# A change to a kernel

A Trainium2 kernel in raw Bass for eight cores. Each change is traced through the code before it is run; then its result is given, and at the end why.

## The inputs

From the reference program:

~~~python
kernel_name = 'mk_macaron_d1_jaxref_1024_1c3033'
def setup_inputs(seed: int = 0):
    np.random.seed(seed)
    _w = jnp.asarray
    def _L0_attn_setup():
        import jax, jax.numpy as jnp
        import numpy as np
        D_MODEL = 1024
        N_HEADS = 16
        D_HEAD = D_MODEL // N_HEADS
        SEQ = 4096
        BATCH = 1
        key = jax.random.key(seed)
        kx, kq, kk, kv, ko = jax.random.split(key, 5)
        scale = (1.0 / D_MODEL) ** 0.5
        return {'x': jax.random.normal(kx, (BATCH, SEQ, D_MODEL), dtype=jnp.float32), 'W_Q': jax.random.normal(kq, (D_MODEL, D_MODEL), dtype=jnp.float32) * scale, 'W_K': jax.random.normal(kk, (D_MODEL, D_MODEL), dtype=jnp.float32) * scale, 'W_V': jax.random.normal(kv, (D_MODEL, D_MODEL), dtype=jnp.float32) * scale, 'W_o': jax.random.normal(ko, (D_MODEL, D_MODEL), dtype=jnp.float32) * scale}
    _L0_attn_in = _L0_attn_setup()
    def _L0_ffn_setup():
        import jax, jax.numpy as jnp
        import numpy as np
        B, S, D, E = (4, 4096, 1024, 8)
        key = jax.random.key(seed)
        k1, k2, k3, k4, k5 = jax.random.split(key, 5)
        scale = 1.0 / np.sqrt(D)
        return {'x': jax.random.normal(k1, (B, S, D), dtype=jnp.float32), 'Wg': jax.random.normal(k2, (D, D), dtype=jnp.float32) * scale, 'bg': jnp.zeros((D,), dtype=jnp.float32), 'We': jax.random.normal(k3, (E, D, D), dtype=jnp.float32) * scale, 'be': jnp.zeros((E, D), dtype=jnp.float32)}
    _L0_ffn_in = _L0_ffn_setup()
    _d = {
        "L0_attn_x": _L0_attn_in["x"],
        "L0_attn_W_Q": _L0_attn_in["W_Q"],
        "L0_attn_W_K": _L0_attn_in["W_K"],
        "L0_attn_W_V": _L0_attn_in["W_V"],
        "L0_attn_W_o": _L0_attn_in["W_o"],
        "L0_ffn_Wg": _L0_ffn_in["Wg"],
        "L0_ffn_bg": _L0_ffn_in["bg"],
        "L0_ffn_We": _L0_ffn_in["We"],
        "L0_ffn_be": _L0_ffn_in["be"],
    }
    _x0 = _d["L0_attn_x"]
    _d["L0_attn_x"] = jax.random.normal(jax.random.fold_in(jax.random.key(seed), 1), (4, 4096, 1024), dtype=_x0.dtype)
    del _x0
    return _d
~~~

## The kernel

This version passes the check below. Parts that the changes do not touch are left out, as marked.

~~~python
import contextlib
import numpy as np
import concourse.bass as bass
import concourse.mybir as mybir
from concourse.bass_utils import run_bass_kernel_spmd
from concourse.bass_core_rust import IndirectOffsetOnAxis
F32 = mybir.dt.float32
BF16 = mybir.dt.bfloat16
F16 = mybir.dt.float16
U32 = mybir.dt.uint32
AX = mybir.AxisListType.X
AF = mybir.ActivationFunctionType
ALU = mybir.AluOpType
B, S, D, H, DH, E = 4, 4096, 1024, 16, 64, 8
NT = S // 128
NOWN = NT // 2
EXP_SHIFT = 20.0
LN_EPS = 1e-5
NEG_BIG = -1e30
SKIP = 65536
X_SCALE = 1024.0
W_TOP = 16384.0
def build_masks(role):
    k = np.arange(128)[:, None]
    q = np.arange(128)[None, :]
    tri = np.where(k > q, NEG_BIG, 0.0)
    blk = np.full((128, 128), NEG_BIG if role == 0 else 0.0)
    return np.ascontiguousarray(np.concatenate([tri, blk], axis=1).astype(np.float32))
class Program:
    def __init__(self, nc):
        self.nc = nc
        self.parts = []
        self.sems = []
        self.end = nc.alloc_semaphore("phase_end")
        self.clear = nc.alloc_semaphore("phase_clear")
    def sem(self, name):
        s = self.nc.alloc_semaphore(name)
        self.sems.append(s)
        return s
    def phase(self, sp, pe, act, dve, pool):
        self.parts.append((sp, pe, act, dve, pool, self.sems))
        for s in self.sems:
            self.nc.release_semaphore(s)
        self.sems = []
    def run(self, e, which):
        for i, part in enumerate(self.parts):
            part[which](e)
            e.drain().then_inc(self.end, 1)
            e.wait_ge(self.end, 5 * (i + 1))
            if which == 4:
                for s in part[5]:
                    e.sem_clear(s)
                e.drain().then_inc(self.clear, 1)
            e.wait_ge(self.clear, i + 1)
def build_program():
    nc = bass.Bass("TRN2", target_bir_lowering=False)
    def din(name, shape):
        return nc.dram_tensor(name, shape, F32, kind="ExternalInput").ap()
    def scratch(name, shape, dt=F32):
        return nc.dram_tensor(name, shape, dt, kind="Internal").ap()
# ... lines 61 to 70 left out
    out_d = nc.dram_tensor("out_d", [NOWN * 128, D], F32, kind="ExternalOutput").ap()
# ... lines 72 to 80 left out
    def const(name, a):
        return nc.inline_tensor(np.ascontiguousarray(a, dtype=np.float32), name=name).ap()
# ... lines 83 to 92 left out
    A = nc.alloc_sbuf_tensor
# ... lines 94 to 109 left out
    PS = [nc.alloc_psum_tensor(f"ps{i}", [128, 1024], F32) for i in range(4)]
# ... lines 111 to 113 left out
    def sem(name):
        return prog.sem(name)
    def sems(name, n):
        return [prog.sem(f"{name}{i}") for i in range(n)]
    def pool_sems(name, n):
        return [nc.alloc_semaphore(f"{name}{i}") for i in range(n)]
# ... lines 120 to 124 left out
        def sp(e):
            for sb, src in consts:
                e.dma_start(out=sb[:], in_=src).then_inc(s_cst, 16)
        def dve(e):
            e.wait_ge(s_cst, 16 * len(consts))
            e.tensor_copy(out=idb[:], in_=id32[:])
            e.tensor_copy(out=maskb[:], in_=maskf[:])
            e.memset(quarter[:, 0:32], 1.0)
            e.memset(quarter[:, 32:128], 0.0)
        def none(e):
            pass
        prog.phase(sp, none, none, dve, none)
    def phase_ffn(tag, src_d, dst_d, ntiles, split):
# ... lines 138 to 140 left out
        def T(name, shape, dt=F32):
            return fs.enter_context(nc.sbuf_tensor(tag + name, shape, dt))
# ... lines 143 to 156 left out
        exps = T("exps", [128, D], BF16)
        bns = [T(f"bns{i}", [128, 12]) for i in range(2)]
        mv = T("mv", [128, ntiles * 2])
        lnvar = T("lnvar", [128, ntiles])
        sume = T("sume", [128, ntiles])
        rec = T("rec", [128, ntiles])
        mx8 = [T(f"mx8{i}", [128, 8]) for i in range(2)]
        nmx = [T(f"nmx{i}", [128, 1]) for i in range(2)]
        mi8 = [T(f"mi8{i}", [128, 8], U32) for i in range(2)]
        eu = [T(f"eu{i}", [128, 1], U32) for i in range(2)]
        ef = [T(f"ef{i}", [128, 1]) for i in range(2)]
        oh = T("oh", [128, ntiles * 8])
        cnt = T("cnt", [128, (ntiles + 1) * 8])
        val = T("val", [128, ntiles * 4])
        cmp_e = T("cmpe", [128, 8 * ntiles])
        tl = T("tl", [128, 8])
        end = T("end", [128, 8])
        base = T("base", [128, 8])
        place = T("place", [128, ntiles * 8])
        slot = T("slot", [128, ntiles])
        ge = T("ge", [128, ntiles * (nb + 1)])
        toh = T("toh", [128, ntiles * nb])
        sdiv = T("sdiv", [128, ntiles])
        pmod = T("pmod", [128, ntiles])
        cmp_b = T("cmpb", [128, nb * 8])
        eb = T("eb", [128, nb])
        same = T("same", [128, nb])
        bsel = T("bsel", [128, nb])
        wsel = T("wsel", [128, nb])
        bidx = T("bidx", [128, nb], U32)
        widx = [T(f"widx{g}", [128, nb], U32) for g in range(4)]
        poh = [T(f"poh{i}", [128, 128]) for i in range(2)]
        tval = [T(f"tval{i}", [128, nb * 4]) for i in range(2)]
        gidx = T("gidx", [128, nb], U32)
        gfl = T("gfl", [128, nb])
        empty = T("empty", [128, nb])
        sfl = T("sfl", [128, nb])
        sidx = T("sidx", [128, nb], U32)
        stat = T("stat", [128, nb * 4])
        xg = [T(f"xg{i}", [128, D]) for i in range(4)]
        xe = [T(f"xe{i}", [128, D]) for i in range(2)]
        eh = [T(f"eh{i}", [128, D], BF16) for i in range(2)]
        el = [T(f"el{i}", [128, D], BF16) for i in range(2)]
        ho = [T(f"ho{i}", [128, D]) for i in range(2)]
        fs.close()
        def v3(t, b):
            return t[:].rearrange("p (a b) -> p a b", b=b)
        wst = [we[:, i * 4096:(i + 1) * 4096].bitcast(F32) for i in range(2)]
        wpt = [we[:, (2 + i) * 4096:(3 + i) * 4096] for i in range(2)]
        mv3, oh3, cnt3, val3 = v3(mv, 2), v3(oh, 8), v3(cnt, 8), v3(val, 4)
        toh3, ge3, stat3 = v3(toh, nb), v3(ge, nb + 1), v3(stat, 4)
        def g(name):
            return sem(tag + "_" + name)
        s_wg = sems(tag + "_wg", 4)
        s_x = sems(tag + "_x", 3)
        s_bn, s_ag, s_lv, s_rs, s_xn = g("bn"), g("ag"), g("lv"), g("rs"), g("xn")
        s_tp, s_xT, s_gm, s_lg, s_mx = g("tp"), g("xT"), g("gm"), g("lg"), g("mx")
        s_ng, s_mi, s_eu, s_ef, s_oh, s_c, s_se = [g(n) for n in ("ng", "mi", "eu", "ef", "oh", "c", "se")]
        s_rt, s_ro, s_wi, s_po, s_tv, s_om, s_gi = [g(n) for n in ("rt", "ro", "wi", "po", "tv", "om", "gi")]
        e_x, e_w = pool_sems(tag + "_ex", 4), pool_sems(tag + "_ew", 4)
        e_b, e_sc = pool_sems(tag + "_eb", 1)[0], pool_sems(tag + "_esc", 2)
        wg32 = we[:].bitcast(F32)
        s_xl, s_mr = g("xl"), g("mr")
        s_am, s_a1, s_at, s_tp1, s_tb, s_ws = [g(n) for n in ("am", "a1", "at", "tp1", "tb", "ws")]
        s_gh, s_gl, s_gs = g("gh"), g("gl"), g("gs")
        w_in = sems(tag + "_win", 2)
        w_hi, w_lo = g("whi"), g("wlo")
        w_out = pool_sems(tag + "_wout", 2) if split else None
        e_xl = g("exl")
        e_xn, e_tp, e_xT, e_mm, e_ad, e_rl, e_fi = [g("e" + n) for n in ("xn", "tp", "xT", "mm", "ad",
                                                                          "rl", "fi")]
        def sp(e):
            def x_load(t):
                if t >= 3:
                    e.wait_ge(s_xn, t - 2)
                e.dma_start(out=xt[t % 3][:], in_=src_d[t * 128:(t + 1) * 128, :]).then_inc(s_x[t % 3], 16)
            def w_load(j):
                if j >= 2:
                    e.wait_ge(w_lo, j - 1)
                e.dma_start(out=wst[j % 2], in_=we_rows[j * 128:(j + 1) * 128, :]).then_inc(w_in[j % 2], 16)
            x_load(0)
            for q in range(4):
                if split:
                    e.dma_start(out=wg32[:, q * 2048:(q + 1) * 2048].rearrange("p (c d) -> p c d", c=2),
                                in_=wg_in[q * 256:(q + 1) * 256, :].rearrange(
                                    "(c p) d -> p c d", p=128)).then_inc(s_wg[q], 16)
                else:
                    e.dma_start(out=wg[:, q * 4096:(q + 1) * 4096],
                                in_=wgp_d[:, q * 4096:(q + 1) * 4096]).then_inc(s_wg[q], 16)
            if split:
                x_load(1)
                x_load(2)
                e.wait_ge(s_gl, 4)
                e.dma_start(out=wgp_d, in_=wg[:]).then_inc(s_gs, 16)
            for t in range(1, ntiles):
                if t >= 3 or not split:
                    x_load(t)
                if split:
                    w_load(t - 1)
            if split:
                w_load(ntiles - 1)
                e.wait_ge(s_gs, 16)
        def pe(e):
            def gate_transposes(t):
                e.wait_ge(s_xn, t + 1)
                if t >= 2:
                    e.wait_ge(s_xl, t - 1)
                for c in range(8):
                    ins = e.transpose(out=PS[t % 2][:, c * 128:(c + 1) * 128],
                                      in_=xln[t % 2][:, c * 128:(c + 1) * 128], identity=id32[:])
                ins.then_inc(s_tp, 1)
            def gate_logits(t):
                e.wait_ge(s_xl, t + 1)
                if t >= 2:
                    e.wait_ge(s_lg, t - 1)
                for c in range(8):
                    if t == 0 and c % 2 == 0:
                        if split:
                            e.wait_ge(s_gl, c // 2 + 1)
                        else:
                            e.wait_ge(s_wg[c // 2], 16)
                    for n in range(2):
                        o = PS[2 + t % 2][:, n * 512:(n + 1) * 512]
                        h, l = xh[t % 2][:, c * 128:(c + 1) * 128], xl[t % 2][:, c * 128:(c + 1) * 128]
                        at = (c // 2) * 4096 + (c % 2) * 1024 + n * 512
                        wh, wl = wg[:, at:at + 512], wg[:, at + 2048:at + 2560]
                        e.matmul(o, h, wh, start=(c == 0), stop=False)
                        e.matmul(o, h, wl, start=False, stop=False)
                        ins = e.matmul(o, l, wh, start=False, stop=(c == 7))
                ins.then_inc(s_gm, 1)
            def greatest():
                e.wait_ge(s_a1, 1)
                e.transpose(out=PS[3][0:1, 0:128], in_=amax1[:], identity=id32[:]).then_inc(s_at, 1)
                e.wait_ge(s_tp1, 1)
                e.matmul(PS[3][:, 512:513], ones128[0:1, :], top1[:], start=True, stop=True).then_inc(s_tb, 1)
            def route():
                e.wait_ge(s_c, ntiles + 1)
                e.wait_ge(s_xl, ntiles)
                e.matmul(PS[0][:, 512:520], ones128[:], cnt3[:, ntiles, :], start=True, stop=True)
                e.matmul(PS[0][:, 0:ntiles * 8], before128[:], oh[:], start=True, stop=False)
                e.matmul(PS[0][:, 0:ntiles * 8], ones128[:], cnt[:, 0:ntiles * 8], start=False,
                         stop=True).then_inc(s_rt, 1)
                for t in range(ntiles):
                    e.wait_ge(s_po, t + 1)
                    e.wait_ge(s_tv, t + 1)
                    e.matmul(PS[1][:, 0:nb * 4], poh[t % 2][:], tval[t % 2][:], start=(t == 0),
                             stop=(t == ntiles - 1)).then_inc(s_om, 1)
            def tile_transposes(s):
                e.wait_ge(e_xn, s + 1)
                if s == 0:
                    e.wait_ge(s_ro, 1)
                if s == 1:
                    e.wait_ge(s_gi, 1)
                if s >= 2:
                    e.wait_ge(e_xl, s - 1)
                for c in range(8):
                    ins = e.transpose(out=PS[s % 2][:, c * 128:(c + 1) * 128],
                                      in_=xe[s % 2][:, c * 128:(c + 1) * 128], identity=id32[:])
                ins.then_inc(e_tp, 1)
            def tile_products(s):
                e.wait_ge(e_xl, s + 1)
                if s < 2:
                    e.wait_ge(s_lg, ntiles)
                else:
                    e.wait_ge(e_rl, s - 1)
                for q in range(4):
                    e.wait_ge(e_w[q], 16 * (s + 1))
                    for c in (2 * q, 2 * q + 1):
                        for n in range(2):
                            o = PS[2 + s % 2][:, n * 512:(n + 1) * 512]
                            xh = eh[s % 2][:, c * 128:(c + 1) * 128]
                            xl = el[s % 2][:, c * 128:(c + 1) * 128]
                            at = q * 4096 + (c % 2) * 1024 + n * 512
                            wh, wl = we[:, at:at + 512], we[:, at + 2048:at + 2560]
                            e.matmul(o, xh, wh, start=(c == 0), stop=False)
                            e.matmul(o, xh, wl, start=False, stop=False)
                            ins = e.matmul(o, xl, wh, start=False, stop=(c == 7))
                    ins.then_inc(e_mm, 1)
            gate_transposes(0)
            if split:
                greatest()
            for t in range(ntiles):
                if t + 1 < ntiles:
                    gate_transposes(t + 1)
                gate_logits(t)
            route()
            tile_transposes(0)
            for s in range(nb):
                if s + 1 < nb:
                    tile_transposes(s + 1)
                tile_products(s)
        def act(e):
            def deviation(t):
                e.wait_ge(s_ag, t + 1)
                e.activation(out=lnvar[:, t:t + 1], in_=mv[:, 2 * t + 1:2 * t + 2], func=AF.Ln,
                             bias=eps_ap).then_inc(s_lv, 1)
                e.wait_ge(s_lv, t + 1)
                e.activation(out=val3[:, t, 3:4], in_=lnvar[:, t:t + 1], func=AF.Exp,
                             scale=-0.5).then_inc(s_rs, 1)
                e.wait_ge(s_mr, t + 1)
                if t >= 2:
                    e.wait_ge(s_tp, t - 1)
                e.activation(out=xln[t % 2][:], in_=xt[t % 3][:], func=AF.Identity, bias=mrs[:, t:t + 1],
                             scale=val3[:, t, 3:4]).then_inc(s_xn, 1)
            def gate_copy(t):
                e.wait_ge(s_tp, t + 1)
                if t >= 2:
                    e.wait_ge(s_gm, t - 1)
                e.activation(out=xh[t % 2][:], in_=PS[t % 2][:], func=AF.Copy, scale=X_SCALE).then_inc(s_xT, 1)
            def gate_weight(q):
                e.wait_ge(s_ws, 1)
                e.activation(out=wg[:, q * 4096:q * 4096 + 2048], in_=wg32[:, q * 2048:(q + 1) * 2048],
                             func=AF.Copy, scale=wscale[:]).then_inc(s_gh, 1)
            def gate_exp(t):
                e.wait_ge(s_ng, t + 1)
                if t >= 1:
                    e.wait_ge(s_se, t)
                e.activation(out=exps[:], in_=lg[t % 2][:], func=AF.Exp, bias=nmx[t % 2][:],
                             accum_out=sume[:, t:t + 1]).then_inc(s_se, 1)
            def tile_copy(s):
                e.wait_ge(e_tp, s + 1)
                if s >= 2:
                    e.wait_ge(e_mm, 4 * (s - 1))
                e.activation(out=eh[s % 2][:], in_=PS[s % 2][:], func=AF.Copy).then_inc(e_xT, 1)
            def tile_relu(s):
                e.wait_ge(e_ad, s + 1)
                if s >= 2:
                    e.wait_ge(e_sc[s % 2], 16 * (s // 2))
                e.activation(out=ho[s % 2][:], in_=PS[2 + s % 2][:], func=AF.Relu,
                             scale=stat3[:, s, 1:2]).then_inc(e_rl, 1)
            def weight_high(j):
                e.wait_ge(w_in[j % 2], 16 * (j // 2 + 1))
                if j >= 2:
                    e.wait_ge(w_out[j % 2], 16 * (j // 2))
                e.activation(out=wpt[j % 2][:, 0:2048], in_=wst[j % 2], func=AF.Copy).then_inc(w_hi, 1)
            deviation(0)
            deviation(1)
            gate_copy(0)
            if split:
                for q in range(4):
                    gate_weight(q)
            for t in range(ntiles):
                if t + 2 < ntiles:
                    deviation(t + 2)
                if t + 1 < ntiles:
                    gate_copy(t + 1)
                if split:
                    weight_high(t)
                gate_exp(t)
            tile_copy(0)
            for s in range(nb):
                if s + 1 < nb:
                    tile_copy(s + 1)
                tile_relu(s)
        def dve(e):
            def gate_norm(t):
                b = t % 2
                e.wait_ge(s_x[t % 3], 16 * (t // 3 + 1))
                if t >= 2:
                    e.wait_ge(s_ag, t - 1)
                e.bn_stats(out=bns[b][:, 0:6], in_=xt[t % 3][:, 0:512])
                e.bn_stats(out=bns[b][:, 6:12], in_=xt[t % 3][:, 512:1024]).then_inc(s_bn, 1)
                e.wait_ge(s_bn, t + 1)
                e.bn_aggr(out=mv[:, 2 * t:2 * t + 2], in_=bns[b][:]).then_inc(s_ag, 1)
                e.wait_ge(s_rs, t + 1)
                e.scalar_tensor_tensor(out=mrs[:, t:t + 1], in0=mv[:, 2 * t:2 * t + 1], scalar=-1.0,
                                       in1=val3[:, t, 3:4], op0=ALU.mult, op1=ALU.mult).then_inc(s_mr, 1)
            def gate_low(t):
                b = t % 2
                e.wait_ge(s_xT, t + 1)
                if t >= 2:
                    e.wait_ge(s_gm, t - 1)
                e.scalar_tensor_tensor(out=xl[b][:], in0=PS[b][:], scalar=X_SCALE, in1=xh[b][:],
                                       op0=ALU.mult, op1=ALU.subtract).then_inc(s_xl, 1)
            def gate_weight():
                for q in range(4):
                    e.wait_ge(s_wg[q], 16)
                    e.tensor_reduce(out=amax[:, q:q + 1], in_=wg32[:, q * 2048:(q + 1) * 2048], axis=AX,
                                    op=ALU.max, apply_absolute_value=True).then_inc(s_am, 1)
                e.wait_ge(s_am, 4)
                e.tensor_reduce(out=amax1[:], in_=amax[:], axis=AX, op=ALU.max).then_inc(s_a1, 1)
                e.wait_ge(s_at, 1)
                e.tensor_reduce(out=top1[:], in_=PS[3][0:1, 0:128], axis=AX, op=ALU.max).then_inc(s_tp1, 1)
                e.wait_ge(s_tb, 1)
                e.tensor_scalar_max(out=topr[:], in0=PS[3][:, 512:513], scalar1=1e-30).then_inc(s_am, 1)
                e.wait_ge(s_am, 5)
                e.tensor_scalar_mul(out=wback[:], in0=topr[:], scalar1=1.0 / (W_TOP * X_SCALE))
                e.reciprocal(out=wscale[:], in_=topr[:]).then_inc(s_am, 1)
                e.wait_ge(s_am, 6)
                e.tensor_scalar_mul(out=wscale[:], in0=wscale[:], scalar1=W_TOP).then_inc(s_ws, 1)
                e.wait_ge(s_ws, 1)
                for q in range(4):
                    e.wait_ge(s_gh, q + 1)
                    e.scalar_tensor_tensor(out=wg[:, q * 4096 + 2048:(q + 1) * 4096],
                                           in0=wg32[:, q * 2048:(q + 1) * 2048], scalar=wscale[:],
                                           in1=wg[:, q * 4096:q * 4096 + 2048], op0=ALU.mult,
                                           op1=ALU.subtract).then_inc(s_gl, 1)
            def gate_choice(t):
                b = t % 2
                e.wait_ge(s_gm, t + 1)
                if t >= 2:
                    e.wait_ge(s_se, t - 1)
                    e.wait_ge(s_mi, t - 1)
                e.scalar_tensor_tensor(out=lg[b][:], in0=PS[2 + b][:], scalar=wback[:], in1=bg_sb[:],
                                       op0=ALU.mult, op1=ALU.add).then_inc(s_lg, 1)
                e.wait_ge(s_lg, t + 1)
                e.max(out=mx8[b][:], in_=lg[b][:]).then_inc(s_mx, 1)
                e.wait_ge(s_mx, t + 1)
                e.tensor_scalar_mul(out=nmx[b][:], in0=mx8[b][:, 0:1], scalar1=-1.0).then_inc(s_ng, 1)
                if t >= 2:
                    e.wait_ge(s_eu, t - 1)
                e.max_index(out=mi8[b][:], in_max=mx8[b][:], in_values=lg[b][:]).then_inc(s_mi, 1)
                e.wait_ge(s_mi, t + 1)
                if t >= 2:
                    e.wait_ge(s_ef, t - 1)
                e.tensor_single_scalar(out=eu[b][:], in_=mi8[b][:, 0:1], scalar=E - 1,
                                       op=ALU.bitwise_and).then_inc(s_eu, 1)
                e.wait_ge(s_eu, t + 1)
                if t >= 2:
                    e.wait_ge(s_oh, t - 1)
                e.tensor_copy(out=ef[b][:], in_=eu[b][:]).then_inc(s_ef, 1)
                e.wait_ge(s_ef, t + 1)
                e.tensor_single_scalar(out=oh3[:, t, :], in_=iota_s[:, 0:8], scalar=ef[b][:],
                                       op=ALU.is_equal).then_inc(s_oh, 1)
                e.wait_ge(s_oh, t + 1)
                e.wait_ge(s_c, t + 1)
                e.tensor_add(out=cnt3[:, t + 1, :], in0=cnt3[:, t, :], in1=oh3[:, t, :]).then_inc(s_c, 1)
            def route():
                e.wait_ge(s_se, ntiles)
                e.tensor_copy(out=val3[:, :, 0], in_=tokno[:, 0:ntiles])
                e.tensor_copy(out=val3[:, :, 2], in_=mv3[:, :, 0])
                e.reciprocal(out=rec[:], in_=sume[:]).then_inc(s_ro, 1)
                e.wait_ge(s_rt, 1)
                e.tensor_tensor(out=v3(cmp_e, ntiles),
                                in0=PS[0][:, 512:520].unsqueeze(2).broadcast_to([128, 8, ntiles]),
                                in1=steps[:, 0:ntiles].unsqueeze(1).broadcast_to([128, 8, ntiles]),
                                op=ALU.is_gt).then_inc(s_ro, 1)
                e.wait_ge(s_ro, 2)
                e.tensor_scalar_mul(out=val3[:, :, 1], in0=rec[:], scalar1=0.5)
                e.tensor_reduce(out=tl[:], in_=v3(cmp_e, ntiles), axis=AX, op=ALU.add).then_inc(s_ro, 1)
                e.wait_ge(s_ro, 3)
                e.tensor_tensor_scan(out=end[:], data0=tl[:], data1=tl[:], initial=0.0, op0=ALU.add,
                                     op1=ALU.bypass).then_inc(s_ro, 1)
                e.wait_ge(s_ro, 4)
                e.tensor_tensor(out=v3(cmp_b, 8), in0=end[:].unsqueeze(1).broadcast_to([128, nb, 8]),
                                in1=iota_s[:, 0:nb].unsqueeze(2).broadcast_to([128, nb, 8]), op=ALU.is_le)
# ... lines 503 to 509 left out
                e.tensor_tensor(out=same[:, 1:nb], in0=eb[:, 1:nb], in1=eb[:, 0:nb - 1],
                                op=ALU.is_equal).then_inc(s_ro, 1)
                e.wait_ge(s_ro, 8)
                e.scalar_tensor_tensor(out=bsel[:], in0=same[:], scalar=float(SKIP), in1=eb[:],
                                       op0=ALU.mult, op1=ALU.add).then_inc(s_ro, 1)
                e.wait_ge(s_ro, 9)
                e.tensor_copy(out=bidx[:], in_=bsel[:])
                e.tensor_scalar(out=wsel[:], in0=bsel[:], scalar1=512.0, scalar2=iota_p[:, 0:1],
                                op0=ALU.mult, op1=ALU.add).then_inc(s_ro, 1)
                e.wait_ge(s_ro, 10)
                for q in range(4):
                    ins = e.tensor_scalar_add(out=widx[q][:], in0=wsel[:], scalar1=128.0 * q)
                ins.then_inc(s_wi, 1)
                e.scalar_tensor_tensor(out=v3(place, 8),
                                       in0=base[:].unsqueeze(1).broadcast_to([128, ntiles, 8]),
                                       scalar=128.0,
                                       in1=PS[0][:, 0:ntiles * 8].rearrange("p (a b) -> p a b", b=8),
                                       op0=ALU.mult, op1=ALU.add).then_inc(s_ro, 1)
                e.wait_ge(s_ro, 11)
                e.tensor_mul(out=place[:], in0=place[:], in1=oh[:]).then_inc(s_ro, 1)
                e.wait_ge(s_ro, 12)
                e.tensor_reduce(out=slot[:], in_=v3(place, 8), axis=AX, op=ALU.add).then_inc(s_ro, 1)
                e.wait_ge(s_ro, 13)
                e.tensor_tensor(out=ge3[:, :, 0:nb + 1],
                                in0=slot[:].unsqueeze(2).broadcast_to([128, ntiles, nb + 1]),
                                in1=steps[:, 0:nb + 1].unsqueeze(1).broadcast_to([128, ntiles, nb + 1]),
                                op=ALU.is_ge).then_inc(s_ro, 1)
                e.wait_ge(s_ro, 14)
                e.tensor_sub(out=toh3[:], in0=ge3[:, :, 0:nb], in1=ge3[:, :, 1:nb + 1])
                e.tensor_reduce(out=sdiv[:], in_=ge3[:, :, 1:nb + 1], axis=AX, op=ALU.add).then_inc(s_ro, 1)
                e.wait_ge(s_ro, 15)
                e.scalar_tensor_tensor(out=pmod[:], in0=sdiv[:], scalar=-128.0, in1=slot[:],
                                       op0=ALU.mult, op1=ALU.add).then_inc(s_ro, 1)
                e.wait_ge(s_ro, 16)
                for t in range(ntiles):
                    if t >= 2:
                        e.wait_ge(s_om, t - 1)
                    e.tensor_single_scalar(out=poh[t % 2][:], in_=iota_c[:], scalar=pmod[:, t:t + 1],
                                           op=ALU.is_equal).then_inc(s_po, 1)
                    e.tensor_tensor(out=v3(tval[t % 2], 4),
                                    in0=toh3[:, t, :].unsqueeze(2).broadcast_to([128, nb, 4]),
                                    in1=val3[:, t, :].unsqueeze(1).broadcast_to([128, nb, 4]),
                                    op=ALU.mult).then_inc(s_tv, 1)
                e.wait_ge(s_om, ntiles)
                e.tensor_copy(out=stat[:], in_=PS[1][:, 0:nb * 4]).then_inc(s_ro, 1)
                e.wait_ge(s_ro, 17)
                e.tensor_scalar(out=gfl[:], in0=stat3[:, :, 0], scalar1=-1.0, scalar2=0.0, op0=ALU.add,
                                op1=ALU.max)
                e.tensor_single_scalar(out=empty[:], in_=stat3[:, :, 0], scalar=0.0,
                                       op=ALU.is_equal).then_inc(s_ro, 1)
                e.wait_ge(s_ro, 18)
                e.tensor_copy(out=gidx[:], in_=gfl[:]).then_inc(s_gi, 1)
                e.tensor_scalar(out=sfl[:], in0=empty[:], scalar1=float(SKIP), scalar2=-1.0,
                                op0=ALU.mult, op1=ALU.add).then_inc(s_ro, 1)
                e.wait_ge(s_ro, 19)
                e.tensor_add(out=sfl[:], in0=sfl[:], in1=stat3[:, :, 0]).then_inc(s_ro, 1)
                e.wait_ge(s_ro, 20)
                e.tensor_copy(out=sidx[:], in_=sfl[:]).then_inc(s_gi, 1)
            def tile_norm(s):
                e.wait_ge(e_x[s % 4], 16 * (s // 4 + 1))
                if s >= 2:
                    e.wait_ge(e_tp, s - 1)
                e.tensor_scalar(out=xe[s % 2][:], in0=xg[s % 4][:], scalar1=stat3[:, s, 2:3],
                                scalar2=stat3[:, s, 3:4], op0=ALU.subtract,
                                op1=ALU.mult).then_inc(e_xn, 1)
            def weight_low(j):
                e.wait_ge(w_hi, j + 1)
                e.tensor_sub(out=wpt[j % 2][:, 2048:4096], in0=wst[j % 2],
                             in1=wpt[j % 2][:, 0:2048]).then_inc(w_lo, 1)
            def tile_low(s):
                e.wait_ge(e_xT, s + 1)
                if s >= 2:
                    e.wait_ge(e_mm, 4 * (s - 1))
                e.tensor_sub(out=el[s % 2][:], in0=PS[s % 2][:], in1=eh[s % 2][:]).then_inc(e_xl, 1)
            def tile_sum(s):
                e.wait_ge(e_mm, 4 * (s + 1))
                e.wait_ge(e_b, 16 * (s + 1))
                e.tensor_add(out=PS[2 + s % 2][:], in0=PS[2 + s % 2][:], in1=beb[:]).then_inc(e_ad, 1)
                e.wait_ge(e_rl, s + 1)
                e.tensor_add(out=ho[s % 2][:], in0=ho[s % 2][:], in1=xg[s % 4][:]).then_inc(e_fi, 1)
            e.memset(cnt[:, 0:8], 0.0).then_inc(s_c, 1)
            gate_norm(0)
            gate_norm(1)
            gate_low(0)
            if split:
                gate_weight()
            for t in range(ntiles):
                if t + 2 < ntiles:
                    gate_norm(t + 2)
                if t + 1 < ntiles:
                    gate_low(t + 1)
                gate_choice(t)
                if split:
                    weight_low(t)
            route()
            tile_norm(0)
            tile_norm(1)
            tile_low(0)
            for s in range(nb):
                if s + 2 < nb:
                    tile_norm(s + 2)
                if s + 1 < nb:
                    tile_low(s + 1)
                tile_sum(s)
        def pool(e):
            def weights(s, q):
                if s >= 1:
                    e.wait_ge(e_mm, 4 * (s - 1) + q + 1)
                    e.wait_ge(e_w[q], 16 * s)
                e.indirect_dma_start(
                    out=we[:, q * 4096:(q + 1) * 4096], out_offset=None, in_=we_d,
                    in_offset=IndirectOffsetOnAxis(ap=widx[q][:, s:s + 1], axis=0),
                    bounds_check=last_row, oob_is_err=False).then_inc(e_w[q], 16)
            def bias(s):
                if s >= 1:
                    e.wait_ge(e_ad, s)
                e.indirect_dma_start(
                    out=beb[:], out_offset=None, in_=be_in,
                    in_offset=IndirectOffsetOnAxis(ap=bidx[:, s:s + 1], axis=0),
                    bounds_check=last_bias, oob_is_err=False).then_inc(e_b, 16)
            def rows(s):
                if s >= 4:
                    e.wait_ge(e_fi, s - 3)
                e.indirect_dma_start(
                    out=xg[s % 4][:], out_offset=None, in_=src_d,
                    in_offset=IndirectOffsetOnAxis(ap=gidx[:, s:s + 1], axis=0)).then_inc(e_x[s % 4], 16)
            def results(s):
                e.wait_ge(e_fi, s + 1)
                e.indirect_dma_start(
                    out=dst_d, out_offset=IndirectOffsetOnAxis(ap=sidx[:, s:s + 1], axis=0),
                    in_=ho[s % 2][:], in_offset=None, bounds_check=last_token,
                    oob_is_err=False).then_inc(e_sc[s % 2], 16)
            last_row, last_bias, last_token = [e.to_reg(n - 1) for n in (E * 512, E, ntok)]
            if split:
                for j in range(ntiles):
                    e.wait_ge(w_lo, j + 1)
                    e.dma_start(out=we_d[j * 128:(j + 1) * 128, :], in_=wpt[j % 2]).then_inc(w_out[j % 2], 16)
                for b in range(2):
                    e.wait_ge(w_out[b], 16 * (ntiles // 2))
            e.wait_ge(s_wi, 1)
            for q in range(4):
                weights(0, q)
            bias(0)
            e.wait_ge(s_gi, 1)
            for s in range(3):
                rows(s)
            e.wait_ge(s_gi, 2)
            for s in range(nb):
                if s + 1 < nb:
                    weights(s + 1, 0)
                    weights(s + 1, 1)
                if s >= 1:
                    results(s - 1)
                if s + 3 < nb:
                    rows(s + 3)
                if s + 1 < nb:
                    weights(s + 1, 2)
                    weights(s + 1, 3)
                    bias(s + 1)
            results(nb - 1)
            for b in range(2):
                e.wait_ge(e_sc[b], 16 * ((nb + 1 - b) // 2))
        prog.phase(sp, pe, act, dve, pool)
    def phase_kvq():
        fs = contextlib.ExitStack()
        def T(name, shape, dt=F32):
            return fs.enter_context(nc.sbuf_tensor("b" + name, shape, dt))
        names = ("wv", "wk", "wq")
        wh = {w: T(w + "h", [128, 8 * D], BF16) for w in names}
        wl = {w: T(w + "l", [128, 8 * D], BF16) for w in names}
        stage = T("stage", [128, 3 * 2048])
        vb = T("vb", [128, H * 512], BF16)
        xt = [T(f"xt{i}", [128, D]) for i in range(3)]
        xln = [T(f"xln{i}", [128, D]) for i in range(2)]
        xh = [T(f"xh{i}", [128, 4 * D], BF16) for i in range(2)]
# ... lines 685 to 703 left out
        def sp(e):
            def x_load(t):
                if t >= 3:
                    e.wait_ge(b_xn, t - 2)
                e.dma_start(out=xt[t % 3][:], in_=x1_d[t * 128:(t + 1) * 128, :]).then_inc(b_x[t % 3], 16)
            for t in range(3):
                x_load(t)
            for j, (w, q) in enumerate(chunks):
                if j == 3:
                    x_load(3)
                if j >= 3:
                    e.wait_ge(b_wl, j - 2)
# ... lines 716 to 719 left out
            for t in range(4, NT):
                x_load(t)
        def pe(e):
            def transposes(t):
                e.wait_ge(b_xn, t + 1)
                if t >= 1:
                    e.wait_ge(b_xl, t)
                for c in range(8):
                    ins = e.transpose(out=PS[0][:, c * 128:(c + 1) * 128],
                                      in_=xln[t % 2][:, c * 128:(c + 1) * 128], identity=id32[:])
                ins.then_inc(b_tp, 1)
            def values(t):
# ... lines 732 to 735 left out
                for n in range(2):
                    o = PS[1 + t % 2][:, n * 512:(n + 1) * 512]
                    for c in range(8):
                        if t == 0 and n == 0 and c % 2 == 0:
                            e.wait_ge(b_wl, c // 2 + 1)
                        h = xh[g % 2][:, i * 1024 + c * 128:i * 1024 + (c + 1) * 128]
# ... lines 742 to 764 left out
            for g in range(ng):
# ... lines 766 to 769 left out
                for c8 in range(8):
                    features(g, c8, "wk", 0)
                    if c8 % 2 == 1 and g + 1 < ng:
                        transposes(4 * (g + 1) + c8 // 2)
                if g == 0:
# ... lines 775 to 777 left out
        def act(e):
            def weight(j):
                w, q = chunks[j]
                e.wait_ge(b_st[j % 3], 16 * (j // 3 + 1))
                e.activation(out=wh[w][:, q * 2048:(q + 1) * 2048],
                             in_=stage[:, (j % 3) * 2048:(j % 3) * 2048 + 2048],
                             func=AF.Copy).then_inc(b_wh, 1)
            def deviation(t):
                e.wait_ge(b_ag, t + 1)
                e.activation(out=lnvar[:, t:t + 1], in_=mv[:, 2 * t + 1:2 * t + 2], func=AF.Ln,
                             bias=eps_ap).then_inc(b_lv, 1)
                e.wait_ge(b_lv, t + 1)
                e.activation(out=rs[:, t:t + 1], in_=lnvar[:, t:t + 1], func=AF.Exp,
                             scale=-0.5).then_inc(b_rs, 1)
            def x_high(t):
                g, i = t // 4, t % 4
                e.wait_ge(b_tp, t + 1)
                if g >= 2:
                    e.wait_ge(b_om, 16 * (g - 1))
                e.activation(out=xh[g % 2][:, i * 1024:(i + 1) * 1024], in_=PS[0][:],
                             func=AF.Copy).then_inc(b_xh, 1)
            def v_high(t):
                g, i = t // 4, t % 4
                e.wait_ge(b_vm, t + 1)
                if i == 0 and g >= 1:
                    e.wait_ge(b_vs, 16 * g)
                e.activation(out=vb4[:, :, i, 0:64],
                             in_=PS[1 + t % 2][:].rearrange("p (h c) -> p h c", c=64),
                             func=AF.Copy).then_inc(b_vh, 1)
            def out_high(g, c8, own):
                n = g * 16 + c8 + 8 * own
                e.wait_ge(b_om, n + 1)
                if c8 == 0 and g >= 1:
                    e.wait_ge(b_qs if own else b_ks, 32 * g)
                width = 256 if own else 512
                buf = qbh if own else kbh
                e.activation(out=buf[:, c8 * width:(c8 + 1) * width],
                             in_=PS[3][:, (n % 2) * 512:(n % 2) * 512 + width],
                             func=AF.Copy).then_inc(b_oh, 1)
            deviation(0)
            deviation(1)
            for t in range(4):
                x_high(t)
                weight(t)
                if t + 2 < 4:
                    deviation(t + 2)
            for g in range(ng):
                for i in range(4):
                    if g == 0:
                        weight(4 + 2 * i)
                        weight(5 + 2 * i)
                    if i == 3 and g + 1 < ng:
                        deviation(4 * (g + 1))
                    v_high(4 * g + i)
                for c8 in range(8):
                    if c8 % 2 == 1 and g + 1 < ng:
                        t = 4 * (g + 1) + c8 // 2
                        if c8 < 7:
                            deviation(t + 1)
                        out_high(g, c8, 0)
                        x_high(t)
# ... lines 839 to 842 left out
        def dve(e):
            def weight(j):
                w, q = chunks[j]
                e.wait_ge(b_wh, j + 1)
                cols = slice(q * 2048, (q + 1) * 2048)
                e.tensor_sub(out=wl[w][:, cols], in0=stage[:, (j % 3) * 2048:(j % 3) * 2048 + 2048],
                             in1=wh[w][:, cols]).then_inc(b_wl, 1)
# ... lines 850 to 863 left out
            def x_low(t):
                g, i = t // 4, t % 4
                e.wait_ge(b_xh, t + 1)
                if g >= 2:
                    e.wait_ge(b_om, 16 * (g - 1))
                cols = slice(i * 1024, (i + 1) * 1024)
                e.tensor_sub(out=xl[g % 2][:, cols], in0=PS[0][:], in1=xh[g % 2][:, cols]).then_inc(b_xl, 1)
            def v_low(t):
                i = t % 4
                e.wait_ge(b_vh, t + 1)
                e.tensor_sub(out=vb4[:, :, i, 64:128],
                             in0=PS[1 + t % 2][:].rearrange("p (h c) -> p h c", c=64),
                             in1=vb4[:, :, i, 0:64]).then_inc(b_vl, 1)
            def out_low(g, c8, own):
                n = g * 16 + c8 + 8 * own
                e.wait_ge(b_oh, n + 1)
                if c8 == 0 and g >= 1:
                    e.wait_ge(b_qs if own else b_ks, 32 * g)
                width = 256 if own else 512
                hi, lo = (qbh, qbl) if own else (kbh, kbl)
                cols = slice(c8 * width, (c8 + 1) * width)
                e.tensor_sub(out=lo[:, cols], in0=PS[3][:, (n % 2) * 512:(n % 2) * 512 + width],
                             in1=hi[:, cols]).then_inc(b_ol, 1)
# ... lines 887 to 893 left out
            for g in range(ng):
                for i in range(4):
                    if g == 0:
                        weight(4 + 2 * i)
                        weight(5 + 2 * i)
                    if i == 3 and g + 1 < ng:
                        norm(4 * (g + 1))
                    v_low(4 * g + i)
                for c8 in range(8):
                    if c8 % 2 == 1 and g + 1 < ng:
                        t = 4 * (g + 1) + c8 // 2
                        if c8 < 7:
# ... lines 906 to 929 left out
    def phase_attention(attT, wo_sb):
        fs = contextlib.ExitStack()
        def T(name, shape, dt=F32):
            return fs.enter_context(nc.sbuf_tensor("a" + name, shape, dt))
        NQ = NOWN * 128
# ... lines 935 to 956 left out
        def first_col(w, m):
            return max(0, m - 4 * w) * 128
        def cols(t, w, m):
            return t[:].rearrange("p (b q) -> p b q", b=2)[:, :, first_col(w, m):512]
        def out_ps(g):
            return PS[2][:, (g % 2) * 512:(g % 2) * 512 + 512]
        def sum_ps(g):
            return PS[3][:, (g % 2) * 512:(g % 2) * 512 + 512]
        def sp(e):
            def head(h):
                b, c, r = h % 2, h // 2, (h % 2) * 64
                if h >= 2:
                    e.wait_ge(a_o, last[(h - 2, 3)] + 1)
                for i, src in enumerate((kh_d, kl_d)):
                    e.dma_start(out=k2[b][i * 64:(i + 1) * 64, :], in_=src[c, r:r + 64, :]).then_inc(a_k[b], 16)
                for buf, src in ((qh, qh_d), (ql, ql_d)):
                    for i in range(2):
                        e.dma_start(out=buf[b][i * 64:(i + 1) * 64, :],
                                    in_=src[c, r:r + 64, :]).then_inc(a_q[b], 16)
                e.dma_start(out=v2[b][:], in_=v_d[h]).then_inc(a_v[b], 16)
# ... lines 977 to 983 left out
        def pe(e):
# ... lines 985 to 1002 left out
            def values(n):
# ... lines 1004 to 1011 left out
                for j in range(2):
                    v = v2[h % 2][:, (2 * m + j) * 128:(2 * m + j + 1) * 128]
                    o = out_ps(g)[:, c0:512]
                    e.matmul(o, v, ph[n % 6][:, j * 512 + c0:j * 512 + 512], start=(m == 0 and j == 0),
                             stop=False, skip_group_check=True)
                    ins = e.matmul(o, v, pl[n % 6][:, j * 512 + c0:j * 512 + 512], start=False,
                                   stop=(m == 4 * w + 3 and j == 1), skip_group_check=True)
                ins.then_inc(a_o, 1)
            def part_sums(n):
                h, w, m = pairs[n]
                g, c0 = h * 4 + w, first_col(w, m)
                if m == 0 and g >= 2:
                    e.wait_ge(a_lr, g - 1)
                for i, (buf, j) in enumerate(((ph, 0), (ph, 1), (pl, 0), (pl, 1))):
                    moving = buf[n % 6][:, j * 512 + c0:j * 512 + 512]
                    if m == 0 and i == 0:
                        ins = e.matmul(sum_ps(g)[:, c0:512], quarter[:], moving, start=True, stop=False,
                                       skip_group_check=True)
# ... lines 1030 to 1034 left out
            def row_sums(g):
                e.wait_ge(a_ss, g + 1)
                e.matmul(sum_ps(g)[0:64, :], first32[:, 0:64], ssum[:], start=True, stop=True).then_inc(a_r, 1)
# ... lines 1038 to 1050 left out
            def exps(n):
                h, w, m = pairs[n]
                e.wait_ge(a_s, n + 1)
                if n >= 3:
                    e.wait_ge(a_pl, n - 2)
                    e.wait_ge(a_h0, n - 2)
                    e.wait_ge(a_h1, n - 2)
                e.activation(out=cols(p32[n % 3], w, m), in_=cols(PS[n % 2], w, m), func=AF.Exp,
                             scale=0.125, bias=shift_ap).then_inc(a_p, 1)
            def high(n):
                h, w, m = pairs[n]
                c0 = first_col(w, m)
                e.wait_ge(a_p, n + 1)
                if n >= 6:
                    e.wait_ge(a_ps, (n - 6) // 2 + 1)
                e.activation(out=ph[n % 6][:, c0:512], in_=p32[n % 3][:, c0:512],
                             func=AF.Copy).then_inc(a_h0, 1)
            def sums(g):
                e.wait_ge(a_ps, (last[(g // 4, g % 4)] + 1) // 2)
                if g >= 1:
                    e.wait_ge(a_r, g)
                e.activation(out=ssum[:], in_=sum_ps(g), func=AF.Copy).then_inc(a_ss, 1)
# ... lines 1073 to 1096 left out
            def parts(n):
                h, w, m = pairs[n]
                e.wait_ge(a_p, n + 1)
                if n >= 6:
                    e.wait_ge(a_ps, (n - 6) // 2 + 1)
                c0 = first_col(w, m)
                e.tensor_copy(out=ph[n % 6][:, 512 + c0:1024],
                              in_=p32[n % 3][:, 512 + c0:1024]).then_inc(a_h1, 1)
                e.wait_ge(a_h0, n + 1)
                e.wait_ge(a_h1, n + 1)
                e.tensor_sub(out=cols(pl[n % 6], w, m), in0=cols(p32[n % 3], w, m),
                             in1=cols(ph[n % 6], w, m)).then_inc(a_pl, 1)
            def finish(g):
                h, w = g // 4, g % 4
                r = (h % 2) * 64
                e.wait_ge(a_ol, g + 1)
                if g >= 1:
                    e.wait_ge(a_at, g)
                e.tensor_add(out=osum[:], in0=out_ps(g)[0:64, :], in1=olow[:]).then_inc(a_os, 1)
                e.wait_ge(a_os, g + 1)
                e.wait_ge(a_rc, g + 1)
                q0 = (h // 2) * NQ + w * 512
                e.tensor_mul(out=attT[r:r + 64, q0:q0 + 512], in0=osum[:], in1=rec[:]).then_inc(a_at, 1)
# ... lines 1120 to 1124 left out
        def none(e):
            pass
        prog.phase(sp, pe, act, dve, none)
    def phase_out(attT, wo_sb):
        fs = contextlib.ExitStack()
        def T(name, shape, dt=F32):
            return fs.enter_context(nc.sbuf_tensor("o" + name, shape, dt))
# ... lines 1132 to 1136 left out
        def sp(e):
            for j in range(NOWN):
                b = j % 2
                if j >= 2:
                    e.wait_ge(o_ad, j - 1)
                e.dma_start(out=x1b[b][:], in_=x1_d[2 * j * 128:(2 * j + 1) * 128, :]).then_inc(o_x[b], 16)
        def pe(e):
            for j in range(NOWN):
                b = j % 2
                if j >= 2:
                    e.wait_ge(o_ad, j - 1)
                for n in range(2):
                    for c in range(8):
                        ins = e.matmul(PS[b][:, n * 512:(n + 1) * 512],
                                       attT[:, c * 2048 + j * 128:c * 2048 + (j + 1) * 128],
                                       wo_sb[:, c * 1024 + n * 512: c * 1024 + n * 512 + 512],
                                       start=(c == 0), stop=(c == 7))
                ins.then_inc(o_mm, 1)
        def dve(e):
            for j in range(NOWN):
                b = j % 2
                e.wait_ge(o_x[b], 16 * (j // 2 + 1))
                e.wait_ge(o_mm, j + 1)
                if j >= 2:
                    e.wait_ge(o_s[b], 16 * (j // 2))
                e.tensor_add(out=x2b[b][:], in0=x1b[b][:], in1=PS[b][:]).then_inc(o_ad, 1)
        def pool(e):
            for j in range(NOWN):
                b = j % 2
                e.wait_ge(o_ad, j + 1)
                e.dma_start(out=x2_d[j * 128:(j + 1) * 128, :], in_=x2b[b][:]).then_inc(o_s[b], 16)
            for b in range(2):
                e.wait_ge(o_s[b], 16 * (NOWN // 2))
        def none(e):
            pass
# ... lines 1172 to 1175 left out
    with contextlib.ExitStack() as kept:
        attT = kept.enter_context(nc.sbuf_tensor("attT", [128, 8 * NOWN * 128], F32))
        wo_sb = kept.enter_context(nc.sbuf_tensor("wo_sb", [128, 8 * D], F32))
# ... lines 1179 to 1183 left out
        def _(e):
            prog.run(e, 0)
        @block.tensor
        def _(e):
            prog.run(e, 1)
        @block.scalar
        def _(e):
            prog.run(e, 2)
        @block.vector
        def _(e):
            prog.run(e, 3)
        @block.gpsimd
        def _(e):
            prog.run(e, 4)
# ... lines 1198 to 1227 left out
def gather_output(results):
    out = np.empty((B, S, D), np.float32)
    for c in range(8):
        b, r = c // 2, c % 2
        sh = np.asarray(results[c]["out_d"]).reshape(NOWN, 128, D)
        for j in range(NOWN):
            g = 2 * j + r
            out[b, g * 128:(g + 1) * 128, :] = sh[j]
    return out
def kernel(**inputs):
    nc = build_program()
    in_maps = stage_inputs(inputs)
    res = run_bass_kernel_spmd(nc, in_maps, core_ids=list(range(8)))
    return gather_output(res.results)
~~~

## The check

Each version is built for the chip and then run in the instruction-level simulator with its race detector on. The run must end, and the outputs must be finite and agree with the reference within bounds. A version can fail by a data race, a semaphore race, a deadlock, NaN or inf, wrong values, a read of memory that it has not written, or a refusal by the build. The simulator fills memory that was never written with NaN and refuses most reads of bytes that still belong to an earlier tile.

## Change 1, to the kernel above

~~~diff
--- before.py
+++ after.py
@@ -235,6 +235,8 @@
                     e.wait_ge(w_lo, j - 1)
                 e.dma_start(out=wst[j % 2], in_=we_rows[j * 128:(j + 1) * 128, :]).then_inc(w_in[j % 2], 16)
             x_load(0)
+            x_load(1)
+            x_load(2)
             for q in range(4):
                 if split:
                     e.dma_start(out=wg32[:, q * 2048:(q + 1) * 2048].rearrange("p (c d) -> p c d", c=2),
@@ -244,13 +246,11 @@
                     e.dma_start(out=wg[:, q * 4096:(q + 1) * 4096],
                                 in_=wgp_d[:, q * 4096:(q + 1) * 4096]).then_inc(s_wg[q], 16)
             if split:
-                x_load(1)
-                x_load(2)
                 e.wait_ge(s_gl, 4)
                 e.dma_start(out=wgp_d, in_=wg[:]).then_inc(s_gs, 16)
             for t in range(1, ntiles):
-                if t >= 3 or not split:
-                    x_load(t)
+                if t + 2 < ntiles:
+                    x_load(t + 2)
                 if split:
                     w_load(t - 1)
             if split:
@@ -353,6 +353,7 @@
                 e.wait_ge(s_lv, t + 1)
                 e.activation(out=val3[:, t, 3:4], in_=lnvar[:, t:t + 1], func=AF.Exp,
                              scale=-0.5).then_inc(s_rs, 1)
+            def normalise(t):
                 e.wait_ge(s_mr, t + 1)
                 if t >= 2:
                     e.wait_ge(s_tp, t - 1)
@@ -389,20 +390,25 @@
                 if j >= 2:
                     e.wait_ge(w_out[j % 2], 16 * (j // 2))
                 e.activation(out=wpt[j % 2][:, 0:2048], in_=wst[j % 2], func=AF.Copy).then_inc(w_hi, 1)
-            deviation(0)
-            deviation(1)
+            for t in range(2):
+                deviation(t)
+                normalise(t)
+            deviation(2)
             gate_copy(0)
             if split:
                 for q in range(4):
                     gate_weight(q)
-            for t in range(ntiles):
-                if t + 2 < ntiles:
-                    deviation(t + 2)
+            for t in range(ntiles + 1):
                 if t + 1 < ntiles:
                     gate_copy(t + 1)
-                if split:
+                if t + 2 < ntiles:
+                    normalise(t + 2)
+                if split and t < ntiles:
                     weight_high(t)
-                gate_exp(t)
+                if t >= 1:
+                    gate_exp(t - 1)
+                if t + 3 < ntiles:
+                    deviation(t + 3)
             tile_copy(0)
             for s in range(nb):
                 if s + 1 < nb:
@@ -418,6 +424,7 @@
                 e.bn_stats(out=bns[b][:, 6:12], in_=xt[t % 3][:, 512:1024]).then_inc(s_bn, 1)
                 e.wait_ge(s_bn, t + 1)
                 e.bn_aggr(out=mv[:, 2 * t:2 * t + 2], in_=bns[b][:]).then_inc(s_ag, 1)
+            def gate_offset(t):
                 e.wait_ge(s_rs, t + 1)
                 e.scalar_tensor_tensor(out=mrs[:, t:t + 1], in0=mv[:, 2 * t:2 * t + 1], scalar=-1.0,
                                        in1=val3[:, t, 3:4], op0=ALU.mult, op1=ALU.mult).then_inc(s_mr, 1)
@@ -588,19 +595,24 @@
                 e.wait_ge(e_rl, s + 1)
                 e.tensor_add(out=ho[s % 2][:], in0=ho[s % 2][:], in1=xg[s % 4][:]).then_inc(e_fi, 1)
             e.memset(cnt[:, 0:8], 0.0).then_inc(s_c, 1)
-            gate_norm(0)
-            gate_norm(1)
+            for t in range(2):
+                gate_norm(t)
+                gate_offset(t)
+            gate_norm(2)
             gate_low(0)
             if split:
                 gate_weight()
-            for t in range(ntiles):
+            for t in range(ntiles + 1):
                 if t + 2 < ntiles:
-                    gate_norm(t + 2)
+                    gate_offset(t + 2)
+                if t >= 1:
+                    gate_choice(t - 1)
                 if t + 1 < ntiles:
                     gate_low(t + 1)
-                gate_choice(t)
-                if split:
-                    weight_low(t)
+                if t + 3 < ntiles:
+                    gate_norm(t + 3)
+                if split and t >= 1:
+                    weight_low(t - 1)
             route()
             tile_norm(0)
             tile_norm(1)
~~~

### Trace

**Step 1. Hunks in order.**
- SP, before the gate weights: `x_load(1)`, `x_load(2)` move ahead of the `s_wg` loads, for both values of `split`. Touches `xt[0..2]`, `s_x[0..2]`.
- SP, loop: `x_load(t)` becomes `x_load(t + 2)` if `t + 2 < ntiles`; `w_load(t - 1)` stays.
- ACT `deviation` is cut; the `xln` write becomes `normalise` (`s_mr`, `s_tp`, `s_xn`).
- ACT main order: prologue dev0, nrm0, dev1, nrm1, dev2, copy0, gate weights. Then trips t = 0..ntiles: copy(t+1), nrm(t+2), `weight_high(t)`, `gate_exp(t - 1)`, dev(t+3).
- DVE `gate_norm` is cut; the `mrs` write becomes `gate_offset`.
- DVE main order: norm0, off0, norm1, off1, norm2, low0, gate weights. Then trips: off(t+2), choice(t-1), low(t+1), norm(t+3), `weight_low(t - 1)`.
- PE and Pool are unchanged. No shape or buffer changes.

**Step 2. Is every tile handled once?** SP loads 0, 1, 2, then t = 1..ntiles-3 gives 3..ntiles-1. ACT: nrm 0, 1, then 2..ntiles-1; dev 0..2, then 3..ntiles-1; exp for trips 1..ntiles gives 0..ntiles-1; `weight_high` is held by `t < ntiles`. DVE: off 0, 1, 2..; norm 0..2, 3..; choice and `weight_low` 0..ntiles-1; low 0, then 1..ntiles-1. Each is ascending, so count waits such as `s_xn >= t + 1` keep their meaning.

**Step 3. Can an early load overwrite a live `xt` slot?** `x_load(3)` waits `e.wait_ge(s_xn, t - 2)` = 1, which is `normalise(0)`, the last reader of `xt[0]`. The other reader, `bn_stats(0)`, precedes it through `s_bn`, `s_ag`, `s_rs`, `s_mr`. `x_load(17)` waits 15, `normalise(14)`, slot 2. The three unguarded loads go to three slots with three semaphores. The next increment of `s_x[0]` comes after `normalise(0)`, whose chain passed the DVE wait for 16, so no wait is met by two loads mixed. The Trainium skill's page on DMA warns that two DMAs in flight on one semaphore can satisfy a wait early; here each semaphore has one in flight.

**Step 4. Prologue, split.** DVE norm0 needs `s_x[0]` 16; ACT dev0 waits `s_ag` 1; off0 waits `s_rs` 1; nrm0 waits `s_mr` 1. The same for tile 1. norm2 needs `s_x[2]`; that load is ahead of SP's `wait_ge(s_gl, 4)`, and norm2 waits `s_ag` 1 for `bns[0]`. dev2 waits `s_ag` 3, met. copy0 waits `s_tp` 1, low0 waits `s_xT` 1, then `gate_weight` on DVE and `greatest` on PE exchange `s_a1`, `s_at`, `s_tp1`, `s_tb`, as neither has moved relative to its partner. ACT waits `s_ws`, DVE waits `s_gh`, SP passes at `s_gl` 4. No cycle.

**Step 5. Do the first trips run?**
- t=0: copy1 needs `s_tp` 2; PE runs T1 on `s_xn` 2, met. off2 needs `s_rs` 3, met by dev2; nrm2 needs `s_mr` 3 and `s_tp` 1. low1 needs `s_xT` 2. norm3 needs `x_load(3)`, on `s_xn` 1. `weight_high(0)` needs `w_load(0)`, behind `x_load(3)`. dev3 needs `s_ag` 4, from norm3.
- t=1: copy2 needs T2 (`s_xn` 3, `s_xl` 1) and `s_gm` 1, from L0. off3 needs dev3. choice0 needs `s_gm` 1; exp0 needs `s_ng` 1. low2, norm4, `weight_low(0)` on `w_hi` 1, then dev4 on `s_ag` 5.
- t=2: copy3 needs `s_gm` 2: L1 needs `s_xl` 2, from trip 0. `weight_high(2)` needs `w_in[0]` 32; `w_load(2)` needs `w_lo` 1, from DVE trip 1; `w_out[0]` 16 needs the Pool store on `w_lo` 1.

**Step 6. A middle trip, t=10.** Could ACT and DVE each hold the other? DVE off12 needs dev12, at the end of ACT trip 9, which needs norm12 of DVE trip 9, before any ACT trip 10 work. choice9 needs L9: `s_xl` 10 (trip 8) and `s_lg` 8 (choice7, trip 8); its own wait `s_se` 8 is exp7 in ACT trip 8. copy11 needs T11: `s_xn` 12 is nrm11 from ACT trip 9, `s_xl` 10 is met. exp9 needs choice9, which needs nothing of ACT trip 10. `weight_high(10)` needs `w_load(10)`, on `w_lo` 9, `weight_low(8)` in DVE trip 9. SP's preceding `x_load(13)` needs `s_xn` 11, met. norm12 needs `x_load(12)`, behind `w_load(8)` on `w_lo` 7 (DVE trip 8). Every edge points backwards.

**Step 7. Buffers reused with the extra lag.**
- `xln[t % 2]`: nrm(t+2) waits `s_tp` t+1, T(t) finished.
- `xh`: copy(t+1) waits `s_gm` t; L(t-1) itself waited for low(t-1), so the DVE read of `xh` is over too. `xl`: same `s_gm` t.
- `bns`: norm(t) waits `s_ag` t-1.
- `lg`, `nmx`: choice(t) waits `s_se` t-1, exp(t-2); `mx8`, `mi8` keep their own waits.
- `mrs` and `val3` take one column per tile; off(t) reads `mv` after `s_rs`, itself after `s_ag`, so the write has completed although one engine does both. The Trainium skill's Vector page warns that same-engine reads need such a wait. `normalise` reads `val3` after `s_mr`, which follows `s_rs`.

**Step 8. PSUM banks.** Each `PS` tensor has two banks. T(t+1) writes `PS[(t+1) % 2]` after `s_xl` t, so copy(t-1) and low(t-1) are done. L(t) writes `PS[2 + t % 2]` after `s_lg` t-1, choice(t-2); the delayed choice(t-1) reads the other tensor. L1 enters `PS[3]` after `s_xl` 2, and low1 follows DVE's `greatest` reads in order: the last is gated by `s_am` 5. Copy and low of one tile are ordered by `s_xT`.

**Step 9. Weight staging over `we`.** `wst` overlays `wg32`; `w_load(0)` stays behind `s_gl` 4, after all readers. `w_load(j)` waits `w_lo` j-1, so ACT and DVE have both read the slot. `wpt` is rewritten after `w_out`. At the end, `weight_low(ntiles - 1)` precedes `route()`; Pool's `weights(0, q)` waits all of `w_out` and `s_wi`, so nothing overlaps.

**Step 10. Last trip and hand-over.** At t = ntiles, DVE does choice and `weight_low` of the last tile, ACT does its exp. DVE `route` waits `s_se` ntiles, met. PE `route` waits `s_c` ntiles+1 and `s_xl` ntiles before reusing `PS[0]` and `PS[1]`; `tile_products` waits `s_lg` ntiles. The non-split case drops the weight work, and `gate_logits(0)` waits `s_wg`, whose loads have no waits ahead.

**Step 11. Left-out lines.** Some middle lines of `route` and the declarations near `xt`, `wg`, `mrs` are left out; the change does not alter their use.

**Step 12. Forecast.** No fault found. The riskiest access is the early load into `xt[t % 3]` with `bn_stats` run three tiles ahead; it is closed by `e.wait_ge(s_xn, t - 2)`. The riskiest order is `gate_exp(t - 1)` before `deviation(t + 3)`, closed by choice(t-1) standing near the front of the DVE trip. A pass is expected.

Verdict before the run: it passes the check (chance of passing: 92 in 100).

### Result

The version passed the check. It also gave the right result on a Trainium2 chip.

## Why change 1 passed

A near version deadlocked:

~~~text
DeadlockException: Deadlock detected!
simulate(): machine quiescent with 5 timeline(s) still parked — deadlock:
  Core 0: SP waits for DVE, DVE waits for SP.
  Core 0: SP is stuck at I-74 (EventSemaphore, just before kernel.py:236): fa_wlo (Sem159) is 0 and must be >= 1. DVE I-30315 (TensorTensor, kernel.py:584) would add 1, but comes 7 instructions after I-30308, where DVE is stuck; 31 more instructions would add to it.
  Core 0: DVE is stuck at I-30308 (EventSemaphore, just before kernel.py:423): fa_x1 (Sem108) is 16 and must be >= 32. SP I-77 (DMACopy, kernel.py:232) would add 16, but comes 3 instructions after I-74, where SP is stuck; 9 more instructions would add to it.
[cut]
~~~

From that version to this one:

~~~diff
--- before.py
+++ after.py
@@ -250,6 +250,6 @@
                 e.dma_start(out=wgp_d, in_=wg[:]).then_inc(s_gs, 16)
             for t in range(1, ntiles):
-                if t >= 3:
-                    x_load(t)
+                if t + 2 < ntiles:
+                    x_load(t + 2)
                 if split:
                     w_load(t - 1)
~~~

The order most easily broken is on SP, whose loads of tokens and weights share one in-order instruction stream, while DVE now runs `gate_norm(t + 3)` before `weight_low(t - 1)`.

In DVE trip 1, `gate_norm(4)` waits for `s_x[1]` to reach 32, which takes `x_load(4)`. `weight_low(0)`, the first to add to `w_lo`, comes after it. On SP, `w_load(2)` waits for `w_lo` 1. So `x_load(4)` must stand before `w_load(2)`. The line `x_load(t + 2)` puts it at t = 2, ahead of `w_load(1)`, where it waits only for `s_xn` 2. In general `x_load(t + 3)` follows no weight load later than `w_load(t - 1)`, whose wait for `w_lo` t - 2 (from t = 3 on) is met by `weight_low(t - 3)`, two DVE trips before `gate_norm(t + 3)`.

The near version loaded tile t at trip t. There `x_load(4)` followed `w_load(2)`. The message names that cycle: SP stuck with `fa_wlo` 0 of 1, DVE stuck with `fa_x1` 16 of 32. The DMA I-77 is `x_load(4)`, three after I-74, and the TensorTensor I-30315 is `weight_low(0)`, seven after I-30308. The rule, from code and message: a load must not queue behind a wait that only its own consumer's later work can meet. The near version on a chip: not run; likely the same hang.

The trace in hindsight. The forecast was right. Step 6 decided it: it follows the norm's load back through SP to `w_lo`. One statement there is false: "on `w_lo` 7 (DVE trip 8)". The seventh increment is `weight_low(6)`, which `weight_low(t - 1)` places in trip 7; the edge still points back from `gate_norm(12)` in trip 9.

Step 5 lists norm4 at t=1 without its load, the very wait on which the near version stuck; `x_load(4)` stands before `w_load(1)`, so it holds. Step 12 names the `xt` overwrite and the exp order, not this SP order. The other counts agree on recounting. Step 11 admits left-out lines, on which no verdict rests. The passes on simulator and chip show no deadlock in the exp and deviation order.

To carry over. When a consumer is moved further ahead in a software pipeline, recheck the issuing order on the queue that feeds it: each load must precede any wait on that queue that only the consumer engine's later instructions can meet, with the first trips counted by hand.
